# Causal multi-head attention with ALiBi and a top-2 mixture of experts

A Trainium2 kernel in raw Bass, and a series of changes to it. Each change is traced through the code, then its result is given.

The kernel runs five phases, `project`, `route`, `attend`, `experts` and `combine`, each with one program per engine. Inside a phase the engines are ordered only by counting semaphores, and many buffers are small rings, some with free slots credited by an initial `sem_inc`. `attend` works through units of score columns: TensorE fills `spsum`, ScalarE writes exponentials into a ring of three `probs` slots, Pool masks the diagonal blocks, and TensorE accumulates the weighted values in `cpsum`. `experts` gathers token rows by index, runs them through the expert weights and scatters the results to DRAM. `combine` handles 16 pairs of token tiles in a ring of four slots: it transposes and normalises the attention sums, projects them, and adds the input and the two weighted expert rows.

## The inputs

The reference program's inputs, by name, type and shape:

~~~text
L0_attn_x: float32 [4, 1024, 256]
L0_attn_Wq: float32 [256, 256]
L0_attn_Wk: float32 [256, 256]
L0_attn_Wv: float32 [256, 256]
L0_attn_Wo: float32 [256, 256]
L0_attn_bo: float32 [256]
L0_ffn_router_logits: float32 [256, 8]
L0_ffn_gating_einsum: float32 [8, 2, 256, 256]
L0_ffn_linear: float32 [8, 256, 256]
L0_ffn_per_expert_scale: float32 [8]
L0_ffn_router_scale: float32 [256]
~~~

## The kernel

This version passes the check below. Parts that the changes do not touch are left out, as marked.

~~~python
from contextlib import ExitStack
import concourse.bass as bass
from concourse import mybir
import numpy as np
P = 128
F32 = mybir.dt.float32
BF16 = mybir.dt.bfloat16
I32 = mybir.dt.int32
U32 = mybir.dt.uint32
U16 = mybir.dt.uint16
ALU = mybir.AluOpType
ACT = mybir.ActivationFunctionType
AX_X = mybir.AxisListType.X
ds = bass.ds
B, S, D = 4, 1024, 256
NH, HD = 16, 16
TOK = B * S
NT = TOK // P
DH = D // P
NQ = NH // 4
NE, HID = 8, 256
CH = 512
NC = TOK // CH
NST = 2 * TOK // P + NE
LN_EPS, RMS_EPS = 1e-5, 1e-6
NEG = -1e30
KT = S // P
Q_PART = [0, 1, 2, 0, 1, 0]
K_PART = [0, 0, 0, 1, 1, 2]
R_ALIBI = 6 * HD
R_MAX = R_ALIBI + 6
ROWS = R_MAX + 3
VW = HD + 1
SCALE = float(HD) ** -0.5
UNITS = [
    [(0, 0, 0, 512)],
    [(0, 0, 512, 512)],
    [(0, 1, 128, 384), (384, 3, 384, 128)],
    [(0, 1, 512, 512)],
    [(0, 2, 256, 256), (256, 6, 768, 256)],
    [(0, 2, 512, 512)],
    [(0, 3, 512, 512)],
    [(0, 4, 512, 512)],
    [(0, 5, 640, 384), (384, 7, 896, 128)],
]
NU = len(UNITS)
DIAG = [[c for c, kt, q0, _ in u if q0 == kt * P] for u in UNITS]
MASKED = [sum(map(len, DIAG[:u])) for u in range(NU + 1)]
PRING = 3
ITEMS = [(h, qt) for h in range(4) for qt in (7, 0, 6, 1, 5, 2, 4, 3)]
NI = len(ITEMS) + 1
LEAD = 12
SLOTS = 4 * NU
FIRST_PART = 24
def slot_items():
    ahead1 = [(1, k) for k in range(LEAD, NI)]
    ahead2 = [(2, k) for k in range(LEAD)]
    out, done = [], 0
    for s in range(SLOTS):
        if s < FIRST_PART:
            upto = (s + 1) * len(ahead1) // FIRST_PART
            out.append(ahead1[done:upto])
            done = upto
        else:
            n = s - FIRST_PART
            out.append(ahead2[n:n + 1])
    return out
SLOT_ITEMS = slot_items()
assert sum(map(len, SLOT_ITEMS)) == NI
def project(nc, ins, scratch, keep):
    with ExitStack() as ctx:
        sb = lambda name, shape, dt=F32: ctx.enter_context(nc.sbuf_tensor(name, shape, dt))
        ps = lambda name, shape: ctx.enter_context(nc.psum_tensor(name, shape, F32))
        sem = lambda name: ctx.enter_context(nc.semaphore(name))
# ... lines 75 to 84 left out
        rsq = sb("rsq", [P, 2, 4])
        xT = sb("xT", [P, 2, DH, CH])
        rest = sb("rest", [P, 2, CH])
        parts = sb("parts", [P, NQ, 3, CH], BF16)
        vt = sb("vt", [P, 2, 4, NQ, 4, VW])
        unused = sb("unused", [P, NST, 2], I32)
        tpsum = ps("tpsum", [P, DH, CH])
        qkpsum = ps("qkpsum", [P, 2, CH])
        vpsum = ps("vpsum", [P, 2, CH])
        weights_in = sem("weights_in")
        unused_set = sem("unused_set")
# ... lines 96 to 120 left out
        RING = 2
        def chunks(eng, body):
            with eng.Fori(0, NC // 2 - 1) as i:
                body(2 * i, 0, True, i)
                body(2 * i + 1, 1, True, i)
            body(NC - 2, 0, True, NC // 2 - 1)
            body(NC - 1, 1, False, NC // 2 - 1)
        x_rows = ins["x"].rearrange("(c t p) d -> c p t d", c=NC, p=P)
        xn_rows = scratch["xn"].rearrange("(c t p) d -> c p t d", c=NC, p=P)
        @block.sync
        def _(sp):
# ... lines 132 to 141 left out
            def stores(c, par, load):
                sp.wait_ge(xn_ready, c + 1)
                sp.dma_start(xn_rows[ds(c, 1)].rearrange("a p t d -> (a p) t d"), xn[:, par]).then_inc(x_stored[par], 16)
                if load:
                    sp.dma_start(x_in[:, par], x_rows[ds(c + 2, 1)].rearrange("a p t d -> (a p) t d")).then_inc(x_loaded[par], 16)
                for q in range(NQ):
                    sp.wait_ge(p3_ready, 4 * c + q + 1 + RING)
                    sp.dma_start(scratch["qk"][q].rearrange("a p t -> p a t")[:, :, ds(CH * c, CH)],
                                 parts[:, q]).then_inc(parts_stored[q], 16)
                sp.wait_ge(v_taken, 4 * c + 4 + RING)
                for q in range(NQ):
                    sp.dma_start(scratch["v"][q].rearrange("(t p) w -> p t w", p=P)[:, ds(4 * c, 4), :],
# ... lines 154 to 168 left out
        def _(pool):
            pool.sem_inc(p3_ready, RING)
            pool.memset(ident[:, :], 0.0).then_inc(pool_step, 1)
            pool.memset(mhalf[:, :], -0.5).then_inc(const_set, 1)
            pool.wait_ge(pool_step, 1)
            pool.affine_select(out=ident[:, :], in_=ident[:, :], compare_op=ALU.not_equal, fill=1.0,
                               base=0, pattern=[[-1, P]], channel_multiplier=1).then_inc(const_set, 1)
            pool.memset(vt[:, :, :, :, :, :].rearrange("p b t q h w -> p (b t q h) w")[:, :, HD:VW], 1.0).then_inc(ones_set, 1)
            pool.wait_ge(const_set, 2)
            STEPS = 3
            def rstds(c, par):
                k = 1 + STEPS * c
                pool.wait_ge(mv_ready, c + 1)
                pool.sem_inc(passed, 1)
                pool.tensor_scalar(veps[:, par], mv[:, par, :, 1], LN_EPS, None, ALU.add).then_inc(pool_step, 1)
                pool.wait_ge(pool_step, k + 1)
                pool.tensor_tensor(rstd[:, par], veps[:, par], mhalf[:, 0:4], ALU.pow).then_inc(rstd_ready, 1)
                pool.wait_ge(rstd_ready, c + 1)
                pool.tensor_tensor(rsq[:, par], rstd[:, par], rstd[:, par], ALU.mult).then_inc(pool_step, 1)
                pool.wait_ge(pool_step, k + 2)
                pool.tensor_tensor(keep["msq"][:, ds(4 * c, 4)], rsq[:, par], mv[:, par, :, 1], ALU.mult).then_inc(pool_step, 1)
            rstds(0, 0)
            pool.iota(unused[:, :, 0], pattern=[[0, NST]], base=0, channel_multiplier=1).then_inc(unused_set, 1)
            pool.iota(unused[:, :, 1], pattern=[[P, NST]], base=2 * TOK, channel_multiplier=1).then_inc(unused_set, 1)
            def body(c, par, nxt, i):
                if nxt:
                    rstds(c + 1, 1 - par)
                for q in range(NQ):
                    pool.wait_ge(p2_ready, 4 * c + q + 1)
                    pool.tensor_tensor(parts[:, q, 2], rest[:, q % 2], parts[:, q, 1], ALU.subtract).then_inc(p3_ready, 1)
            chunks(pool, body)
        @block.vector
        def _(dve):
# ... lines 202 to 228 left out
            def body(c, par, nxt, i):
                if nxt:
                    normalise(c + 1, 1 - par, i + par)
                for q in range(NQ):
# ... lines 233 to 235 left out
                    dve.tensor_tensor(rest[:, q % 2], qkpsum[:, q % 2], parts[:, q, 0], ALU.subtract).then_inc(rest_ready, 1)
                    dve.wait_ge(rest_ready, n + 1 + RING)
                    dve.tensor_copy(parts[:, q, 1], rest[:, q % 2]).then_inc(p2_ready, 1)
                if nxt:
# ... lines 240 to 242 left out
        def _(act):
            act.sem_inc(v_taken, RING)
            def evacuate(c, par):
                act.wait_ge(tp_ready, 2 * c + 1)
                act.activation(xT[:, par, 0], tpsum[:, 0], ACT.Copy).then_inc(xT0_ready, 1)
            evacuate(0, 0)
            act.wait_ge(ones_set, 1)
            def body(c, par, nxt, i):
                for q in range(NQ):
                    n = 4 * c + q
                    act.wait_ge(qk_ready, n + 1)
                    act.wait_ge(parts_stored[q], 16 * (c + 1))
                    act.activation(parts[:, q, 0], qkpsum[:, q % 2], ACT.Copy).then_inc(p1_ready, 1)
                if nxt:
                    evacuate(c + 1, 1 - par)
                act.wait_ge(v_stored[par], 16 * NQ * (i + 1))
                for t in range(4):
                    act.wait_ge(v_ready, 4 * c + t + 1)
                    act.activation(vt[:, par, t].rearrange("p q h w -> p (q h) w")[:, :, 0:HD],
                                   vpsum[:, t % 2, 0:D].rearrange("p (g w) -> p g w", w=HD), ACT.Copy)
                    act.activation(keep["logits"][:, ds(4 * c + t, 1), :].rearrange("p a e -> p (a e)"),
                                   vpsum[:, t % 2, D:D + NE], ACT.Copy).then_inc(v_taken, 1)
            chunks(act, body)
        @block.tensor
        def _(pe):
            pe.wait_ge(const_set, 2)
            def transposes(c, par):
                pe.wait_ge(xn_ready, c + 1)
                for dh in range(DH):
                    for t in range(4):
                        last = pe.transpose(tpsum[:, dh, t * P:(t + 1) * P], xn[:, par, t, dh * P:(dh + 1) * P], ident[:, :])
                    last.then_inc(tp_ready, 1)
            transposes(0, 0)
            pe.wait_ge(weights_in, 64)
            pe.wait_ge(rweight_set, 1)
            def body(c, par, nxt, i):
                pe.wait_ge(xT0_ready, c + 1)
                pe.wait_ge(xT1_ready, c + 1)
                for q in range(NQ):
                    pe.wait_ge(rest_ready, 4 * c + q + 1)
                    for dh in range(DH):
                        last = pe.matmul(qkpsum[:, q % 2], w_qk[:, dh, q], xT[:, par, dh], start=dh == 0, stop=dh == DH - 1)
                    last.then_inc(qk_ready, 1)
                if nxt:
                    transposes(c + 1, 1 - par)
                for t in range(4):
                    pe.wait_ge(v_taken, 4 * c + t + 1)
                    for dh in range(DH):
                        last = pe.matmul(vpsum[:, t % 2, 0:D + NE], xT[:, par, dh, t * P:(t + 1) * P], w_vr[:, dh],
                                         start=dh == 0, stop=dh == DH - 1)
                    last.then_inc(v_ready, 1)
            chunks(pe, body)
def route(nc, ins, scratch, keep):
    with ExitStack() as ctx:
        sb = lambda name, shape, dt=F32: ctx.enter_context(nc.sbuf_tensor(name, shape, dt))
        sem = lambda name: ctx.enter_context(nc.semaphore(name))
        counts = ctx.enter_context(nc.psum_tensor("counts", [P, 2, CH], F32))
# ... lines 300 to 338 left out
        def _(sp):
            sp.dma_start(escale[:, :], ins["expert_scale"].partition_broadcast(P)).then_inc(scale_in, 16)
            sp.wait_ge(scale_in, 16)
        @block.gpsimd
        def _(pool):
            pool.tensor_scalar(msqe[:, :], keep["msq"][:, :], RMS_EPS, None, ALU.add).then_inc(pool_step, 1)
            pool.wait_ge(pool_step, 1)
            pool.tensor_tensor(rms[:, :], msqe[:, :], keep["mhalf"][:, 0:NT], ALU.pow).then_inc(rms_ready, 1)
            pool.iota(rank_of[:, :], pattern=[[-1, NE]], base=NE, channel_multiplier=0, allow_small_or_imprecise_dtypes=True).then_inc(pool_set, 1)
            pool.iota(tile_no[:, :, :], pattern=[[1, NST], [0, NE]], base=0, channel_multiplier=0, allow_small_or_imprecise_dtypes=True).then_inc(pool_set, 1)
            pool.memset(reset[:, :, :], 1.0).then_inc(pool_step, 1)
            pool.memset(ones[:, :], 1.0).then_inc(pool_set, 1)
            pool.wait_ge(pool_step, 2)
            pool.memset(reset[:, :, 0:1], 0.0).then_inc(pool_set, 1)
            pool.wait_ge(pool_set, 4)
            pool.affine_select(out=tri[:, :], in_=ones[:, :], compare_op=ALU.is_gt, fill=0.0,
                               base=0, pattern=[[1, P]], channel_multiplier=-1).then_inc(pool_set, 1)
            for k in range(2):
                for c in range(2):
                    pool.iota(keep["entries"][:, k, :, c], pattern=[[P, NT]], base=k * c * TOK, channel_multiplier=1).then_inc(pool_set, 1)
            mask = keep["mask"]
            pool.memset(mask[:, :], 0.0).then_inc(pool_step, 1)
            pool.wait_ge(pool_step, 3)
            pool.affine_select(out=mask[:, :], in_=mask[:, :], compare_op=ALU.is_ge, fill=NEG,
                               base=S - P, pattern=[[-1, S]], channel_multiplier=1).then_inc(pool_set, 1)
        @block.tensor
        def _(pe):
            pe.wait_ge(pool_set, 5)
            pe.wait_ge(both_ready, 1)
            rhs = both[:, :, :].rearrange("p t e -> p (t e)")
            pe.matmul(counts[:, 0, 0:NT * NE], tri[:, :], rhs, start=True, stop=True)
            pe.matmul(counts[:, 1, 0:NT * NE], ones[:, :], rhs, start=True, stop=True).then_inc(counted, 1)
        @block.scalar
        def _(act):
            act.wait_ge(shifted, 1)
            act.activation(expd[:, :, :], expd[:, :, :], ACT.Exp).then_inc(exp_ready, 1)
# ... lines 375 to 441 left out
def attend(nc, ins, scratch, keep):
    with ExitStack() as ctx:
        sb = lambda name, shape, dt=F32: ctx.enter_context(nc.sbuf_tensor(name, shape, dt))
        sem = lambda name: ctx.enter_context(nc.semaphore(name))
# ... lines 446 to 455 left out
        mpsum = ctx.enter_context(nc.psum_tensor("mpsum", [P, 2, S], F32))
        spsum = ctx.enter_context(nc.psum_tensor("spsum", [P, 2, CH], F32))
        cpsum = ctx.enter_context(nc.psum_tensor("cpsum", [P, 2, CH], F32))
# ... lines 459 to 476 left out
        RING = 2
# ... lines 478 to 480 left out
        STACK_DMAS = 2 * len(Q_PART)
# ... lines 482 to 490 left out
        def _(sp):
# ... lines 492 to 494 left out
            def load(b, hq):
# ... lines 496 to 500 left out
                sp.dma_start(vs[hq][:, :, :, :].rearrange("p t h w -> p t (h w)"),
                             scratch["v"][hq][ds(S * b, S), :].rearrange("(t p) w -> p t w", p=P)).then_inc(v_in[hq], 16)
            def maxima_rows(n, hq):
                sp.wait_ge(max_split, n + 1)
                for j in range(3):
                    sp.dma_start(qs[hq][R_MAX + j:R_MAX + j + 1, :, :], mparts[:, hq % 2, j, :]).then_inc(mrow_in[hq], 16)
            def tile_entries(t, par):
                sp.dma_start(entries[:, par], keep["entries"][:, :, ds(2 * t, 2), :]).then_inc(entries_in[par], 16)
                sp.dma_start(slots[:, par], keep["slot"][:, :, ds(2 * t, 2)]).then_inc(entries_in[par], 16)
            for hq in range(3):
                load(0, hq)
# ... lines 512 to 514 left out
            def body(t, b, hq, has):
                par = hq % 2
                if has(3):
                    sp.wait_ge(pv_done, PRING + NU * t)
                    load(*quad(b, hq, 3))
                if has(1):
# ... lines 521 to 528 left out
        def _(pool):
            def body(t, b, hq, has):
                par = hq % 2
                wait_apart(pool, entries_in[par], 32 * (2 * b + hq // 2 + 1))
                for i in range(2):
                    for k in range(2):
                        pool.indirect_dma_start(scratch["map"], bass.IndirectOffsetOnAxis(ap=slots[:, par, k, i:i + 1].bitcast(U32), axis=0),
                                                entries[:, par, k, i, :], None).then_inc(entries_out[par], 16)
                for j in range(1, NU + 1):
                    if j == NU and not has(1):
                        continue
                    mask_unit(NU * t + j, j % NU)
            def mask_unit(n, u):
                if not DIAG[u]:
                    return
                wait_apart(pool, exp_done, 4 * n + 4 + RING)
                for c in DIAG[u]:
                    part = probs[:, u % PRING, :, c:c + P]
                    pool.affine_select(out=part, in_=part, compare_op=ALU.is_ge, fill=0.0, base=0,
                                       pattern=[[0, 4], [1, P]], channel_multiplier=-1).then_inc(masked, 1)
            mask_unit(0, 0)
            steps(pool, body)
        @block.vector
        def _(dve):
            dve.sem_inc(m_taken, RING)
            dve.memset(cpsum[:, :, :], 0.0).then_inc(cleared, 1)
            def item(t, hq, k):
                n = NI * t + k
                slot = (NI * hq + k) % RING
                dve.wait_ge(m_taken, n + 1)
                wait_apart(dve, m_ready, n + 1)
                if k < NI - 1:
                    h, qt = ITEMS[k]
                    w = (qt + 1) * P
                    last = dve.tensor_tensor_reduce(junk[:, slot, 0:w], mpsum[:, slot, 0:w], keep["mask"][:, S - w:S], 1.0, 3 * NEG,
                                                    ALU.add, ALU.max, maxima[:, hq % 2, h, qt:qt + 1])
                    last.then_inc(m_taken, 1)
                    return
                mT = mpsum[0:4 * KT, slot, 0:P]
                parts = mparts[:, hq % 2]
                dve.tensor_scalar(parts[:, 0], mT, -1.0, None, ALU.mult).then_inc(max_step, 1)
                dve.wait_ge(max_step, 3 * t + 1)
                dve.scalar_tensor_tensor(mrest[:, :], mT, -1.0, parts[:, 0], ALU.mult, ALU.subtract).then_inc(m_taken, 1)
                dve.wait_ge(m_taken, n + 1 + RING)
                dve.tensor_copy(parts[:, 1], mrest[:, :]).then_inc(max_step, 1)
                dve.wait_ge(max_step, 3 * t + 2)
                dve.tensor_tensor(parts[:, 2], mrest[:, :], parts[:, 1], ALU.subtract).then_inc(max_step, 1)
                dve.wait_ge(max_step, 3 * t + 3)
                dve.sem_inc(max_split, 1)
# ... lines 578 to 588 left out
        def _(act):
            act.sem_inc(exp_done, RING)
            def exps(n, u, heads):
                for h in heads:
                    m = 4 * n + h
                    act.wait_ge(s_ready, m + 1)
                    if h == 0:
                        act.wait_ge(pv_done, n + 1)
                    act.activation(probs[:, u % PRING, h], spsum[:, h % 2], ACT.Exp, scale=SCALE).then_inc(exp_done, 1)
            exps(0, 0, range(4))
            def body(t, b, hq, has):
                for u in range(1, NU):
                    exps(NU * t + u, u, range(4))
                if has(1):
                    exps(NU * t + NU, 0, range(4))
                act.wait_ge(pv_done, NU * t + NU + PRING)
                act.activation(keep["ctxT"][:, ds(t, 1), 0:CH].rearrange("p a c -> p (a c)"), cpsum[:, 0], ACT.Copy)
                act.activation(keep["ctxT"][:, ds(t, 1), CH:S].rearrange("p a c -> p (a c)"), cpsum[:, 1], ACT.Copy).then_inc(ctx_taken, 1)
            steps(act, body)
        @block.tensor
        def _(pe):
            pe.sem_inc(pv_done, PRING)
            pe.sem_inc(ctx_taken, 1)
            pe.wait_ge(cleared, 1)
            pe.wait_ge(const_in, 16 * 2 * NQ)
            def item(t, b, hq, k):
                n = NI * t + k
                slot = (NI * hq + k) % RING
                if k == 0:
                    pe.wait_ge(stack_in[hq], 16 * STACK_DMAS * (b + 1))
                pe.wait_ge(m_taken, n + 1)
                if k < NI - 1:
                    h, qt = ITEMS[k]
                    w = (qt + 1) * P
                    for c in range(0, w, CH):
                        e = min(w, c + CH)
                        last = pe.matmul(mpsum[:, slot, c:e], qs[hq][0:R_MAX, h, qt * P:(qt + 1) * P], ks[hq][0:R_MAX, h, c:e],
                                         start=True, stop=True)
                    last.then_inc(m_ready, 1)
                else:
                    pe.wait_ge(m_taken, n + RING)
                    pe.transpose(mpsum[0:4 * KT, slot, 0:P], maxima[:, hq % 2].rearrange("p h q -> p (h q)"), keep["ident"][:, :]).then_inc(m_ready, 1)
            def scores(n, hq, u, h):
                m = 4 * n + h
                pe.wait_ge(exp_done, m + 1)
                for c, kt, q0, w in UNITS[u]:
                    last = pe.matmul(spsum[:, h % 2, c:c + w], ks[hq][:, h, kt * P:(kt + 1) * P], qs[hq][:, h, q0:q0 + w],
                                     start=True, stop=True)
                last.then_inc(s_ready, 1)
            def weighted(n, t, b, hq, u):
                pe.wait_ge(exp_done, 4 * n + 4 + RING)
                if DIAG[u]:
                    pe.wait_ge(masked, MASKED[NU] * t + MASKED[u + 1])
                if u == 0:
                    pe.wait_ge(v_in[hq], 16 * (b + 1))
                    pe.wait_ge(ctx_taken, t + 1)
                for c, kt, q0, w in UNITS[u]:
                    half = q0 // CH
                    for h in range(4):
                        last = pe.matmul(cpsum[32 * h:32 * h + VW, half, q0 - half * CH:q0 - half * CH + w], vs[hq][:, kt, h], probs[:, u % PRING, h, c:c + w],
                                         start=kt == 0, stop=kt == (3 if half == 0 else 7), tile_position=(0, 32 * h), skip_group_check=True)
                last.then_inc(pv_done, 1)
            for k in range(NI):
                item(0, 0, 0, k)
            pe.wait_ge(mrow_in[0], 48)
            for k in range(LEAD):
                item(1, 0, 1, k)
                if k % 3 == 0:
                    scores(0, 0, 0, k // 3)
            def body(t, b, hq, has):
                for j in range(1, NU + 1):
                    u, n = j % NU, NU * t + j
                    b1, hq1 = quad(b, hq, 1) if j == NU else (b, hq)
                    for h in range(4):
                        if j < NU or has(1):
                            if u == 0 and h == 0:
                                pe.wait_ge(mrow_in[hq1], 48 * (b1 + 1))
                            scores(n, hq1, u, h)
                        for ahead, k in SLOT_ITEMS[4 * (j - 1) + h]:
                            if has(ahead):
                                item(t + ahead, *quad(b, hq, ahead), k)
                    weighted(n - 1, t, b, hq, j - 1)
            steps(pe, body)
def experts(nc, ins, scratch, keep):
    RR = 4
    AHEAD = 6
    with ExitStack() as ctx:
        sb = lambda name, shape, dt=F32: ctx.enter_context(nc.sbuf_tensor(name, shape, dt))
        sem = lambda name: ctx.enter_context(nc.semaphore(name))
        w_gu = sb("w_gu", [P, NE * DH, 2 * HID])
        w_down = sb("w_down", [P, NE * DH, D])
        rows = sb("rows", [P, RR, D])
        from_row = sb("from_row", [P, RR, 2], I32)
        to_row = sb("to_row", [P, RR, 2], I32)
        xT = sb("xTs", [P, 2, DH, P])
        gate = sb("gate", [P, 2, HID])
        hid = sb("hid", [P, 2, HID])
        hT = sb("hT", [P, 2, DH, P])
        y = sb("y", [P, 2, D])
        tp = ctx.enter_context(nc.psum_tensor("tp", [P, 2, CH], F32))
        gu = ctx.enter_context(nc.psum_tensor("gu", [P, 2, CH], F32))
        hp = ctx.enter_context(nc.psum_tensor("hp", [P, 2, CH], F32))
        yp = ctx.enter_context(nc.psum_tensor("yp", [P, 2, CH], F32))
        w_in = sem("w_in")
        from_in = [sem(f"from_in{i}") for i in range(RR)]
        to_in = [sem(f"to_in{i}") for i in range(RR)]
# ... lines 695 to 703 left out
        def tiles(eng, body):
            with eng.Fori(0, NST // 2) as i:
                for par in range(2):
                    body(2 * i + par, par, i)
        @block.sync
        def _(sp):
            for e in range(NE):
                sp.dma_start(w_gu[:, e * DH:(e + 1) * DH], ins["w_gu"][:, e * DH:(e + 1) * DH]).then_inc(w_in, 16)
                sp.dma_start(w_down[:, e * DH:(e + 1) * DH], ins["w_down"][:, e * DH:(e + 1) * DH]).then_inc(w_in, 16)
            sp.sem_inc(tp_ready, RR)
            sp.sem_inc(y_free, RR)
            def from_rows(s, m):
                sp.wait_ge(tp_ready, s + 1)
                sp.dma_start(from_row[:, m], slot_map[ds(s, 1)].rearrange("a p c -> (a p) c")).then_inc(from_in[m], 16)
            def to_rows(s, m):
                sp.wait_ge(y_free, s + 1)
                sp.dma_start(to_row[:, m], slot_map[ds(s, 1)].rearrange("a p c -> (a p) c")).then_inc(to_in[m], 16)
            for m in range(RR):
                from_rows(m, m)
            with sp.Fori(0, NST // RR - 1) as i:
                for m in range(RR):
                    from_rows(RR * (i + 1) + m, m)
                    to_rows(RR * i + m, m)
            for m in range(RR):
                to_rows(NST - RR + m, m)
        @block.gpsimd
        def _(pool):
            def gather(s, m, i):
                pool.wait_ge(from_in[m], 16 * (i + 1))
                pool.sem_inc(passed, 1)
                pool.indirect_dma_start(rows[:, m], None, scratch["xn"],
                                        bass.IndirectOffsetOnAxis(ap=from_row[:, m, 0:1].bitcast(U32), axis=0)).then_inc(rows_in[m], 16)
            def scatter(s, m, i, first=False):
                pool.wait_ge(to_in[m], 16 * (i + 1))
                pool.wait_ge(y_ready, s + 1)
                if not first:
                    pool.wait_ge(y_out[(m - 1) % RR], 16 * (i + 1 - (m == 0)))
                    pool.sem_inc(y_free, 1)
                pool.indirect_dma_start(scratch["y"], bass.IndirectOffsetOnAxis(ap=to_row[:, m, 1:2].bitcast(U32), axis=0),
                                        y[:, m % 2], None).then_inc(y_out[m], 16)
            for s in range(AHEAD):
                gather(s, s % RR, s // RR)
            scatter(0, 0, 0, first=True)
            gather(AHEAD, AHEAD % RR, AHEAD // RR)
            turns = (NST - 1 - AHEAD) // RR
            with pool.Fori(0, turns) as i:
                for j in range(1, RR + 1):
                    scatter(RR * i + j, j % RR, i + j // RR)
                    gather(RR * i + j + AHEAD, (j + AHEAD) % RR, i + (j + AHEAD) // RR)
            for s in range(RR * turns + 1, NST):
                scatter(s, s % RR, s // RR)
                if s + AHEAD < NST:
                    gather(s + AHEAD, (s + AHEAD) % RR, (s + AHEAD) // RR)
            for m in range(RR):
                pool.wait_ge(y_out[m], 16 * (NST // RR))
        @block.scalar
        def _(act):
            def xT_copy(s, par):
                act.wait_ge(tp_ready, s + 1 + RR)
                act.activation(xT[:, par].rearrange("p a t -> p (a t)"), tp[:, par, 0:D], ACT.Copy).then_inc(xT_ready, 1)
            def gelu(s, par):
                act.wait_ge(gu_ready, s + 1)
                act.activation(gate[:, par], gu[:, par, 0:HID], ACT.Gelu_apprx_tanh).then_inc(gate_ready, 1)
            def store(s, par):
                act.wait_ge(yp_ready, s + 1)
                act.wait_ge(y_free, s + 1 + RR - 2)
                act.activation(y[:, par], yp[:, par, 0:D], ACT.Copy).then_inc(y_ready, 1)
            xT_copy(0, 0)
            gelu(0, 0)
            xT_copy(1, 1)
            gelu(1, 1)
            xT_copy(2, 0)
            with act.Fori(0, NST // 2 - 2) as i:
                for par in range(2):
                    s = 2 * i + 2 + par
                    gelu(s, par)
                    xT_copy(s + 1, 1 - par)
                    store(s - 2, par)
            gelu(NST - 2, 0)
            xT_copy(NST - 1, 1)
            store(NST - 4, 0)
            gelu(NST - 1, 1)
            for s in range(NST - 3, NST):
                store(s, s % 2)
        @block.vector
        def _(dve):
            def body(s, par, i):
                dve.wait_ge(gate_ready, s + 1)
                dve.tensor_tensor(hid[:, par], gu[:, par, HID:2 * HID], gate[:, par], ALU.mult).then_inc(hid_ready, 1)
                dve.wait_ge(hp_ready, s + 1)
                dve.tensor_copy(hT[:, par].rearrange("p a t -> p (a t)"), hp[:, par, 0:HID]).then_inc(hT_ready, 1)
            tiles(dve, body)
        @block.tensor
        def _(pe):
            pe.wait_ge(w_in, 16 * 2 * NE)
            def rows_T(s, m, i):
                pe.wait_ge(rows_in[m], 16 * (i + 1))
# ... lines 801 to 803 left out
            def gate_up(s, par):
                e = pe.value_load(keep["tile_expert"][0:1, ds(s, 1)], min_val=0, max_val=NE - 1)
                pe.wait_ge(xT_ready, s + 1)
                for dh in range(DH):
                    last = pe.matmul(gu[:, par], xT[:, par, dh], w_gu[:, ds(e * DH + dh, 1)].rearrange("p a c -> p (a c)"),
                                     start=dh == 0, stop=dh == DH - 1)
                last.then_inc(gu_ready, 1)
# ... lines 811 to 813 left out
                    last = pe.transpose(hp[:, par, dh * P:(dh + 1) * P], hid[:, par, dh * P:(dh + 1) * P], keep["ident"][:, :])
                last.then_inc(hp_ready, 1)
            def down(s, par):
                e = pe.value_load(keep["tile_expert"][0:1, ds(s, 1)], min_val=0, max_val=NE - 1)
                pe.wait_ge(hT_ready, s + 1)
                for dh in range(DH):
                    last = pe.matmul(yp[:, par, 0:D], hT[:, par, dh], w_down[:, ds(e * DH + dh, 1)].rearrange("p a c -> p (a c)"),
                                     start=dh == 0, stop=dh == DH - 1)
                last.then_inc(yp_ready, 1)
            rows_T(0, 0, 0)
            gate_up(0, 0)
            rows_T(1, 1, 0)
            gate_up(1, 1)
            hidden_T(0, 0)
            rows_T(2, 2, 0)
            with pe.Fori(0, NST // RR - 1) as i:
                for j in range(2, 2 + RR):
                    s, par = RR * i + j, j % 2
                    gate_up(s, par)
                    hidden_T(s - 1, 1 - par)
                    rows_T(s + 1, (j + 1) % RR, i + (j + 1) // RR)
                    down(s - 2, par)
            gate_up(NST - 2, 0)
            hidden_T(NST - 3, 1)
            rows_T(NST - 1, RR - 1, NST // RR - 1)
            down(NST - 4, 0)
            gate_up(NST - 1, 1)
            hidden_T(NST - 2, 0)
            down(NST - 3, 1)
            hidden_T(NST - 1, 1)
            down(NST - 2, 0)
            pe.wait_ge(y_ready, NST - 2)
            down(NST - 1, 1)
def combine(nc, ins, scratch, keep, out):
    with ExitStack() as ctx:
        sb = lambda name, shape, dt=F32: ctx.enter_context(nc.sbuf_tensor(name, shape, dt))
        sem = lambda name: ctx.enter_context(nc.semaphore(name))
        NP, PB = NT // 2, KT // 2
        LOADS = 5
        w_o = sb("w_o", [P, DH, D])
        bias = sb("bias", [P, D])
        sums = sb("sums", [P, PB, NQ, 2 * P])
        xr = sb("xr", [P, PB, 2, D])
        wts = sb("wts", [P, PB, 2, 2])
        inv = sb("inv", [P, 2, NH])
        ctxn = sb("ctxn", [P, 2, NH, HD])
        ctxnT = sb("ctxnT", [P, 2, 2, D])
        yk = sb("yk", [P, PB, 2, 2, D])
        xb = sb("xb", [P, 2, 2, D])
        acc = sb("acc", [P, 3, 2, D])
        done = sb("done", [P, 2, 2, D])
        sumsT = ctx.enter_context(nc.psum_tensor("sumsT", [P, 2, CH], F32))
        backT = ctx.enter_context(nc.psum_tensor("backT", [P, 2, CH], F32))
        proj = ctx.enter_context(nc.psum_tensor("proj", [P, 2, CH], F32))
        w_in = sem("wo_in")
        loaded = [sem(f"loaded{i}") for i in range(PB)]
        out_done = [sem(f"out_done{i}") for i in range(2)]
        sumsT_ready, inv_ready, norm_ready = sem("sumsT_ready"), sem("inv_ready"), sem("norm_ready")
        backT_ready, ctxnT_ready, proj_ready = sem("backT_ready"), sem("ctxnT_ready"), sem("proj_ready")
        xb_ready, acc_ready, one_ready, pair_done = sem("xb_ready"), sem("acc_ready"), sem("one_ready"), sem("pair_done")
        block = ctx.enter_context(nc.Block())
        x_rows = ins["x"].rearrange("(g p) d -> p g d", p=P)
        y_rows = [scratch["y"][k * TOK:(k + 1) * TOK].rearrange("(g p) d -> p g d", p=P) for k in range(2)]
        out_rows = out.rearrange("(g p) d -> p g d", p=P)
        RING = 2
        def pairs(eng, body):
            with eng.Fori(0, B - 1) as b:
                for p in range(1, PB + 1):
                    body(b, p)
            for p in range(1, PB + 1):
                body(B - 1, p)
        def exists(b, p):
            return not isinstance(b, int) or PB * b + p < NP
        @block.sync
        def _(sp):
            sp.dma_start(w_o[:, :, :], ins["w_o"]).then_inc(w_in, 16)
            sp.dma_start(bias[:, :], ins["bo"].partition_broadcast(P)).then_inc(w_in, 16)
            for i in range(2):
                sp.sem_inc(out_done[i], 16)
            def load(b, p):
                g = 2 * (PB * b + p)
                sp.dma_start(sums[:, p], keep["ctxT"][:, ds(NQ * b, NQ), 2 * P * p:2 * P * (p + 1)]).then_inc(loaded[p], 16)
                sp.dma_start(xr[:, p], x_rows[:, ds(g, 2), :]).then_inc(loaded[p], 16)
                for k in range(2):
                    sp.dma_start(yk[:, p, k], y_rows[k][:, ds(g, 2), :]).then_inc(loaded[p], 16)
                sp.dma_start(wts[:, p], keep["weight"][:, :, ds(g, 2)]).then_inc(loaded[p], 16)
            def store(b, p):
                sp.wait_ge(pair_done, PB * b + p + 1 + RING)
                sp.dma_start(out_rows[:, ds(2 * (PB * b + p), 2), :], done[:, p % 2]).then_inc(out_done[p % 2], 16)
            for p in range(PB):
                load(0, p)
            with sp.Fori(0, B - 1) as b:
                for p in range(PB):
                    store(b, p)
                    load(b + 1, p)
            for p in range(PB):
                store(B - 1, p)
            for i in range(2):
                sp.wait_ge(out_done[i], 16 + 16 * (NP // 2))
        @block.gpsimd
        def _(pool):
            pool.wait_ge(w_in, 32)
            with pool.Fori(0, B) as b:
                for p in range(PB):
                    pool.wait_ge(loaded[p], 16 * LOADS * (b + 1))
                    pool.wait_ge(pair_done, PB * b + p + 1)
                    pool.tensor_tensor(xb[:, p % 2], xr[:, p], bias[:, :].rearrange("p (a d) -> p a d", a=1).to_broadcast([P, 2, D]), ALU.add).then_inc(xb_ready, 1)
        @block.tensor
        def _(pe):
            pe.sem_inc(norm_ready, 1)
            pe.wait_ge(w_in, 32)
            def turn(b, p):
                p, b = p % PB, b + p // PB
                pe.wait_ge(loaded[p], 16 * LOADS * (b + 1))
                pe.wait_ge(norm_ready, PB * b + p + 1)
                for t in range(2):
                    for q in range(NQ):
                        last = pe.transpose(sumsT[:, t, P * q:P * (q + 1)], sums[:, p, q, P * t:P * (t + 1)], keep["ident"][:, :])
                last.then_inc(sumsT_ready, 1)
            def turn_back(b, p):
                p, b = p % PB, b + p // PB
                pe.wait_ge(norm_ready, PB * b + p + 2)
                for t in range(2):
                    for dh in range(DH):
                        last = pe.transpose(backT[:, p % 2, D * t + P * dh:D * t + P * (dh + 1)],
                                            ctxn[:, t].rearrange("p h w -> p (h w)")[:, P * dh:P * (dh + 1)], keep["ident"][:, :])
                last.then_inc(backT_ready, 1)
            def project_pair(b, p):
                p, b = p % PB, b + p // PB
                pe.wait_ge(ctxnT_ready, PB * b + p + 1)
                for t in range(2):
                    for dh in range(DH):
                        last = pe.matmul(proj[:, p % 2, D * t:D * (t + 1)], ctxnT[:, p % 2, t, P * dh:P * (dh + 1)], w_o[:, dh],
                                         start=dh == 0, stop=dh == DH - 1)
                last.then_inc(proj_ready, 1)
            turn(0, 0)
            turn_back(0, 0)
            turn(0, 1)
            def body(b, p):
                if exists(b, p):
                    turn_back(b, p)
                    if exists(b, p + 1):
                        turn(b, p + 1)
                project_pair(b, p - 1)
            pairs(pe, body)
        @block.scalar
        def _(act):
            with act.Fori(0, B) as b:
                for p in range(PB):
                    act.wait_ge(backT_ready, PB * b + p + 1)
                    act.wait_ge(pair_done, PB * b + p + 1)
                    act.activation(ctxnT[:, p % 2].rearrange("p t c -> p (t c)"), backT[:, p % 2], ACT.Copy).then_inc(ctxnT_ready, 1)
        @block.vector
        def _(dve):
            dve.sem_inc(pair_done, RING)
            dve.wait_ge(w_in, 32)
            def normalise(b, p):
                p, b = p % PB, b + p // PB
                n = PB * b + p
                dve.wait_ge(sumsT_ready, n + 1)
                heads = sumsT[:, :, :].rearrange("p t (h w) -> p t h w", w=32)
                for t in range(2):
                    dve.reciprocal(inv[:, t], heads[:, t, :, HD]).then_inc(inv_ready, 1)
                if not isinstance(b, int) or n > 0:
                    dve.wait_ge(backT_ready, n)
                dve.wait_ge(inv_ready, 2 * n + 2)
                for t in range(2):
                    last = dve.tensor_tensor(ctxn[:, t], heads[:, t, :, 0:HD],
                                             inv[:, t].rearrange("p (h a) -> p h a", a=1).to_broadcast([P, NH, HD]), ALU.mult)
                last.then_inc(norm_ready, 1)
            def total_up(b, p):
# ... lines 985 to 989 left out
                dve.wait_ge(acc_ready, n + 1)
                dve.wait_ge(loaded[p], 16 * LOADS * (b + 1))
                for t in range(2):
                    dve.scalar_tensor_tensor(acc[:, 1, t], yk[:, p, 0, t], wts[:, p, 0, t:t + 1], acc[:, 0, t], ALU.mult, ALU.add).then_inc(one_ready, 1)
# ... lines 994 to 1000 left out
            def body(b, p):
                if exists(b, p + 1):
                    normalise(b, p + 1)
                total_up(b, p - 1)
            pairs(dve, body)
def build(nc, ins, out):
    with ExitStack() as ctx:
        sb = lambda name, shape, dt=F32: ctx.enter_context(nc.sbuf_tensor(name, shape, dt))
        keep = {
# ... lines 1010 to 1017 left out
            "tile_expert": sb("tile_expert", [1, NST], I32),
            "ctxT": sb("ctxT", [P, B * NQ, S]),
        }
        scratch = {
            "xn": nc.dram_tensor("xn_rows", [TOK, D], F32).ap(),
            "qk": nc.dram_tensor("qk_parts", [NQ, 3, P, TOK], BF16).ap(),
            "v": nc.dram_tensor("v_rows", [NQ, TOK, 4 * VW], F32).ap(),
            "map": nc.dram_tensor("slot_map", [NST * P, 2], I32).ap(),
            "y": nc.dram_tensor("expert_rows", [2 * TOK + NST * P, D], F32).ap(),
# ... lines 1027 to 1032 left out
def bf16_bits(a):
    bits = np.asarray(a, np.float32).view(np.uint32)
    return (bits >> 16).astype(np.uint16)
def constants():
    slopes = (2.0 ** (-8.0 * np.arange(1, NH + 1) / NH)).astype(np.float32)
# ... lines 1038 to 1050 left out
def kernel(L0_attn_x, L0_attn_Wq, L0_attn_Wk, L0_attn_Wv, L0_attn_Wo, L0_attn_bo, L0_ffn_router_logits,
# ... lines 1052 to 1076 left out
    for name, a in arrays.items():
        ap = nc.dram_tensor(name, a.shape, mybir.dt.from_np(a.dtype), kind="ExternalInput").ap()
        ins[name[3:]] = ap.bitcast(BF16) if a.dtype == np.uint16 else ap
    out = nc.dram_tensor("out", (TOK, D), F32, kind="ExternalOutput").ap()
# ... lines 1081 to 1084 left out
~~~

## The check

Each version is built for the chip and then run in the instruction-level simulator with its race detector on. The run must end, and the outputs must be finite and agree with the reference within bounds. A version can fail by a data race (a PSUM bank conflict among them), a semaphore race, a deadlock, NaN or inf, wrong values, a read of memory that it has not written, or a refusal by the build. The simulator fills memory that was never written with NaN and refuses most reads of bytes that still belong to an earlier tile.

## Change 1, to the kernel above

~~~diff
--- before.py
+++ after.py
@@ -46,6 +46,13 @@
 NU = len(UNITS)
 DIAG = [[c for c, kt, q0, _ in u if q0 == kt * P] for u in UNITS]
 MASKED = [sum(map(len, DIAG[:u])) for u in range(NU + 1)]
+def pv_halves(unit):
+    diagonal = [(c, kt, q0, P) for c, kt, q0, _ in unit if q0 == kt * P]
+    if diagonal:
+        return [(c + P, kt, q0 + P, w - P) for c, kt, q0, w in unit if w > P], diagonal
+    (c, kt, q0, w), = unit
+    return [(c, kt, q0, w // 2)], [(c + w // 2, kt, q0 + w // 2, w // 2)]
+PV = [pv_halves(u) for u in UNITS]
 PRING = 3
 ITEMS = [(h, qt) for h in range(4) for qt in (7, 0, 6, 1, 5, 2, 4, 3)]
 NI = len(ITEMS) + 1
@@ -849,7 +856,7 @@
         sb = lambda name, shape, dt=F32: ctx.enter_context(nc.sbuf_tensor(name, shape, dt))
         sem = lambda name: ctx.enter_context(nc.semaphore(name))
         NP, PB = NT // 2, KT // 2
-        LOADS = 5
+        LOADS = 4
         w_o = sb("w_o", [P, DH, D])
         bias = sb("bias", [P, D])
         sums = sb("sums", [P, PB, NQ, 2 * P])
@@ -869,6 +876,7 @@
         loaded = [sem(f"loaded{i}") for i in range(PB)]
         out_done = [sem(f"out_done{i}") for i in range(2)]
         sumsT_ready, inv_ready, norm_ready = sem("sumsT_ready"), sem("inv_ready"), sem("norm_ready")
+        staged = sem("staged")
         backT_ready, ctxnT_ready, proj_ready = sem("backT_ready"), sem("ctxnT_ready"), sem("proj_ready")
         xb_ready, acc_ready, one_ready, pair_done = sem("xb_ready"), sem("acc_ready"), sem("one_ready"), sem("pair_done")
         block = ctx.enter_context(nc.Block())
@@ -892,7 +900,6 @@
                 sp.sem_inc(out_done[i], 16)
             def load(b, p):
                 g = 2 * (PB * b + p)
-                sp.dma_start(sums[:, p], keep["ctxT"][:, ds(NQ * b, NQ), 2 * P * p:2 * P * (p + 1)]).then_inc(loaded[p], 16)
                 sp.dma_start(xr[:, p], x_rows[:, ds(g, 2), :]).then_inc(loaded[p], 16)
                 for k in range(2):
                     sp.dma_start(yk[:, p, k], y_rows[k][:, ds(g, 2), :]).then_inc(loaded[p], 16)
@@ -924,7 +931,7 @@
             pe.wait_ge(w_in, 32)
             def turn(b, p):
                 p, b = p % PB, b + p // PB
-                pe.wait_ge(loaded[p], 16 * LOADS * (b + 1))
+                pe.wait_ge(staged, PB * b + p + 1)
                 pe.wait_ge(norm_ready, PB * b + p + 1)
                 for t in range(2):
                     for q in range(NQ):
@@ -958,11 +965,22 @@
             pairs(pe, body)
         @block.scalar
         def _(act):
-            with act.Fori(0, B) as b:
-                for p in range(PB):
+            def stage(b, p):
+                p, b = p % PB, b + p // PB
+                act.activation(sums[:, p], keep["ctxT"][:, ds(NQ * b, NQ), 2 * P * p:2 * P * (p + 1)], ACT.Copy).then_inc(staged, 1)
+            stage(0, 0)
+            stage(0, 1)
+            def turned(b, p):
                     act.wait_ge(backT_ready, PB * b + p + 1)
                     act.wait_ge(pair_done, PB * b + p + 1)
                     act.activation(ctxnT[:, p % 2].rearrange("p t c -> p (t c)"), backT[:, p % 2], ACT.Copy).then_inc(ctxnT_ready, 1)
+                    if exists(b, p + 2):
+                        stage(b, p + 2)
+            with act.Fori(0, B - 1) as b:
+                for p in range(PB):
+                    turned(b, p)
+            for p in range(PB):
+                turned(B - 1, p)
         @block.vector
         def _(dve):
             dve.sem_inc(pair_done, RING)
~~~

The change fills `sums` with ScalarE copies that increment `staged`, instead of a DMA in `load`, lowers `LOADS` to 4, and adds an unreferenced table `PV`. Two things are to be checked: whether each `stage` overwrites a `sums` slot only after the transposes in `turn` have read it, and whether every wait on `loaded` and `staged` matches the increments made and can be met in each engine's order.

`turn` for pair n = `PB * b + p` reads `sums[:, p]`, slot n % 4, on TensorE. ScalarE's `stage` rewrites that slot for pair n + 4, from `turned` for pair n + 2. That call first waits for `backT_ready` to reach n + 3, an increment on the last transpose of `turn_back` for pair n + 2. `turn` for pair n stands earlier on TensorE, and the Trainium skill's TensorE page says matmuls, of which a transpose is one, complete in program order. The slot has been read before it is overwritten.

`load` now issues four DMAs, `xr`, two `yk` and `wts`, so a batch adds 64 to `loaded[p]`, and Pool and VectorE wait for 64(b + 1). Stages number 2 + 12 + 2 = 16, and `turn` for pair n waits for n + 1.

`turn` for pair n + 2 needs `turned` for pair n, which waits for an earlier `turn_back` and for `pair_done` n + 1. With `RING` = 2 credited, that means pairs up to n - 2, and VectorE's `total_up` for that pair follows `normalise` for pair n, which needs `turn` for pair n and `turn_back` for pair n - 1. Those, and `project_pair` for pair n - 2, stand before `turn` for pair n + 2 on TensorE. No circle closes.

Verdict: it passes the check.

Result: the version passed the check.

## Change 2, to the kernel above

~~~diff
--- before.py
+++ after.py
@@ -826,6 +826,7 @@
             gate_up(1, 1)
             hidden_T(0, 0)
             rows_T(2, 2, 0)
+            pe.wait_ge(w_in, 16 * NE)
             with pe.Fori(0, NST // RR - 1) as i:
                 for j in range(2, 2 + RR):
                     s, par = RR * i + j, j % 2
@@ -849,7 +850,7 @@
         sb = lambda name, shape, dt=F32: ctx.enter_context(nc.sbuf_tensor(name, shape, dt))
         sem = lambda name: ctx.enter_context(nc.semaphore(name))
         NP, PB = NT // 2, KT // 2
-        LOADS = 5
+        LOADS = 4
         w_o = sb("w_o", [P, DH, D])
         bias = sb("bias", [P, D])
         sums = sb("sums", [P, PB, NQ, 2 * P])
@@ -869,6 +870,7 @@
         loaded = [sem(f"loaded{i}") for i in range(PB)]
         out_done = [sem(f"out_done{i}") for i in range(2)]
         sumsT_ready, inv_ready, norm_ready = sem("sumsT_ready"), sem("inv_ready"), sem("norm_ready")
+        staged = sem("staged")
         backT_ready, ctxnT_ready, proj_ready = sem("backT_ready"), sem("ctxnT_ready"), sem("proj_ready")
         xb_ready, acc_ready, one_ready, pair_done = sem("xb_ready"), sem("acc_ready"), sem("one_ready"), sem("pair_done")
         block = ctx.enter_context(nc.Block())
~~~

The change adds a TensorE wait on `w_in` before the main loop of `experts`, lowers `LOADS` in `combine` to 4, and declares a semaphore `staged`. Two things are to be checked: whether `w_in` is certain to reach `16 * NE` where the new wait stands, and whether the waits on `loaded[p]` cover every DMA that `load` issues for that slot.

In `experts`, SP issues two DMAs for each of `NE` = 8 experts on `w_in`, 16 DMAs of 16, or 256 in all. TensorE's program opens with `pe.wait_ge(w_in, 16 * 2 * NE)`, which is that full 256. The added wait asks the same semaphore for 128, later on the same engine and once, ahead of the `Fori`. Nothing printed lowers `w_in`, so this wait is already met when it is reached. `staged` is only declared.

In `combine`, `load` still starts five transfers per slot: `sums`, `xr`, two of `yk`, and `wts`, each adding 16 to `loaded[p]`. With `LOADS = 4` the readers wait for 64(b + 1), while 80(b + 1) is the full count. SP issues the five back to back, and DMAs from one issuing engine need not complete in the order of issue.

At b = 0, Pool's wait on `loaded[0]` for 64 can thus be met by the first four transfers or by the last four, and equally by all but `xr`. Pool then adds `xr[:, p]` to `bias` with nothing showing that `xr` has landed. The wait is ambiguous, and hardware can read stale bytes through it.

Verdict: it fails with a semaphore race.

Result: the version failed with a semaphore race.

~~~text
SemaphoreRace: Pool (I-9379) waits for semaphore $199 loaded0 >= 64, which can be met by SP (I-8366) (incremented it to 16), SP (I-8367) (incremented it to 32), SP (I-8368) (incremented it to 48), SP (I-8369) (incremented it to 64) and also by SP (I-8367) (incremented it to 32), SP (I-8368) (incremented it to 48), SP (I-8369) (incremented it to 64), SP (I-8370) (incremented it to 80): on hardware the wait may pass after either.
~~~

## Change 3, on top of change 1

~~~diff
--- before.py
+++ after.py
@@ -642,19 +642,21 @@
                     last = pe.matmul(spsum[:, h % 2, c:c + w], ks[hq][:, h, kt * P:(kt + 1) * P], qs[hq][:, h, q0:q0 + w],
                                      start=True, stop=True)
                 last.then_inc(s_ready, 1)
-            def weighted(n, t, b, hq, u):
-                pe.wait_ge(exp_done, 4 * n + 4 + RING)
-                if DIAG[u]:
+            def weighted(n, t, b, hq, u, half):
+                if half == 0:
+                    pe.wait_ge(exp_done, 4 * n + 4 + RING)
+                    if u == 0:
+                        pe.wait_ge(v_in[hq], 16 * (b + 1))
+                        pe.wait_ge(ctx_taken, t + 1)
+                elif DIAG[u]:
                     pe.wait_ge(masked, MASKED[NU] * t + MASKED[u + 1])
-                if u == 0:
-                    pe.wait_ge(v_in[hq], 16 * (b + 1))
-                    pe.wait_ge(ctx_taken, t + 1)
-                for c, kt, q0, w in UNITS[u]:
-                    half = q0 // CH
+                for c, kt, q0, w in PV[u][half]:
+                    bank = q0 // CH
                     for h in range(4):
-                        last = pe.matmul(cpsum[32 * h:32 * h + VW, half, q0 - half * CH:q0 - half * CH + w], vs[hq][:, kt, h], probs[:, u % PRING, h, c:c + w],
-                                         start=kt == 0, stop=kt == (3 if half == 0 else 7), tile_position=(0, 32 * h), skip_group_check=True)
-                last.then_inc(pv_done, 1)
+                        last = pe.matmul(cpsum[32 * h:32 * h + VW, bank, q0 - bank * CH:q0 - bank * CH + w], vs[hq][:, kt, h], probs[:, u % PRING, h, c:c + w],
+                                         start=kt == 0 and half == 0, stop=kt == (3 if bank == 0 else 7), tile_position=(0, 32 * h), skip_group_check=True)
+                if half == 1:
+                    last.then_inc(pv_done, 1)
             for k in range(NI):
                 item(0, 0, 0, k)
             pe.wait_ge(mrow_in[0], 48)
@@ -674,7 +676,8 @@
                         for ahead, k in SLOT_ITEMS[4 * (j - 1) + h]:
                             if has(ahead):
                                 item(t + ahead, *quad(b, hq, ahead), k)
-                    weighted(n - 1, t, b, hq, j - 1)
+                        if h % 2 == 1:
+                            weighted(n - 1, t, b, hq, j - 1, h // 2)
             steps(pe, body)
 def experts(nc, ins, scratch, keep):
     RR = 4
~~~

The change splits `weighted` into two halves, issued after the second and fourth `scores` slots, with only the second half waiting on `masked`. Two things are to be checked: whether `start=kt == 0 and half == 0` leaves every column of `cpsum` overwritten once and then accumulated, and whether the first half reads only `probs` columns that `mask_unit` never writes.

`cpsum` is `[P, 2, CH]` in fp32, so each `bank` is one 2 KiB PSUM bank, and head h occupies quadrant h. Unit 0's first half writes columns 128:512 of bank 0 with `start` true. Unit 1's first half writes columns 0:256 of bank 1, also with `start`. The Trainium skill's PSUM page says such a matmul clears the written-bits of the whole bank in its quadrant. The second halves, columns 0:128 and 256:512, therefore find clear bits and overwrite; later `kt` accumulate. Both halves follow the first half's wait on `ctx_taken`.

`mask_unit` writes `probs` columns c to c + 128 for c in `DIAG[u]`: 0 in units 0 and 7, 0 and 384 in units 2 and 8, 0 and 256 in unit 4. First halves read 128:512 in units 0 and 7, 128:384 in units 2 and 8, and 128:256 plus 384:512 in unit 4. None overlap, and second halves wait for `masked`.

A first half's `exp_done` threshold equals that of the preceding `scores` for h = 1, where one is issued. Unit 0's waits on `v_in` and `ctx_taken` now stand before two `scores`, but the load behind `v_in` waits for `pv_done` of earlier quads, and ScalarE's copies behind `ctx_taken` need only scores and weighted sums issued earlier on TensorE. `pv_done` rises only on the second half's last matmul, so slots are released after both halves.

Verdict: it passes the check.

Result: the version passed the check.
